# A change to a kernel

A Trainium2 kernel in raw Bass. Each change is traced through the code before it is run; then its result is given, and at the end why.

## The inputs

The reference program's inputs, by name, type and shape:

~~~text
x: float32 [16, 256, 320]
ctx_2048: float32 [16, 256, 512]
fside_S_0: float32 [256]
L0_xattn_Wq: float32 [320, 320]
L0_xattn_Wk: float32 [512, 320]
L0_xattn_Wv: float32 [512, 320]
L0_xattn_Wk_ip: float32 [512, 320]
L0_xattn_Wv_ip: float32 [512, 320]
L0_xattn_Wout: float32 [320, 320]
L0_xattn_bout: float32 [320]
L1_xattn_W_q: float32 [320, 320]
L1_xattn_W_k: float32 [512, 320]
L1_xattn_W_v: float32 [512, 320]
L1_xattn_W_k_ip: float32 [512, 320]
L1_xattn_W_v_ip: float32 [512, 320]
L1_xattn_W_out: float32 [320, 320]
L1_xattn_b_out: float32 [320]
~~~

## The kernel

This version passes the check below.

~~~python
from contextlib import ExitStack
import concourse.bass as bass
from concourse import mybir
F32 = mybir.dt.float32
F32R = mybir.dt.float32r
BF16 = mybir.dt.bfloat16
ALU = mybir.AluOpType
ACT = mybir.ActivationFunctionType
AX = mybir.AxisListType
B, S, C, CD, H, D = 16, 256, 320, 512, 20, 16
T = 256
HG = 4
SLOT = 32
CC = [(0, 107), (107, 107), (214, 106)]
MT = [(0, 128), (128, 128), (256, 64)]
KC = CD // 128
Q_PARTS = (0, 0, 0, 1, 1, 2)
K_PARTS = (0, 1, 2, 0, 1, 0)
KQ = 16 * len(Q_PARTS)
NATK = KQ
TRK = KQ + 4
LEAD = 11
SCALE = float(D) ** -0.5
EPS = 1e-12
class Plan:
    ENGINES = ("sync", "gpsimd", "scalar", "vector", "tensor")
    def __init__(self, per):
        self.ops = {e: [] for e in self.ENGINES}
        self.count, self.at, self.seen = {}, {}, {e: {} for e in self.ENGINES}
        self.period, self.per = -1, per
        self.starts = {}
    def start(self, period):
        self.period = period
        self.starts[period] = dict(self.count)
    def op(self, eng, fn, need=(), done=None, step=1):
        waits = []
        for label in need:
            if label is None:
                continue
            if label not in self.at:
                idx = label[1][0] if isinstance(label[1], tuple) else label[1]
                assert idx < 0, label
                continue
            kind, value = self.at[label]
            if self.seen[eng].get(kind, 0) < value:
                self.seen[eng][kind] = value
                waits.append((kind, value))
        if done is not None:
            kind, idx = done
            self.count[kind] = self.count.get(kind, 0) + step
            self.at[done] = (kind, self.count[kind])
            self.at[(kind.rstrip("01"), idx)] = (kind, self.count[kind])
            done = kind
        self.ops[eng].append((self.period, tuple(waits), fn, done, step))
    def same(self, p, q, grow):
        for e in self.ENGINES:
            a = [o for o in self.ops[e] if o[0] == p]
            b = [o for o in self.ops[e] if o[0] == q]
            if len(a) != len(b):
                return False
            for x, y in zip(a, b):
                if x[3] != y[3] or [w[0] for w in x[1]] != [w[0] for w in y[1]]:
                    return False
                if any(v + (q - p) * grow.get(k, 0) != w for (k, v), (_, w) in zip(x[1], y[1])):
                    return False
        return True
    def emit(self, nc, ctx):
        last = max(self.starts)
        first = None
        for f in range(1, last):
            grow = {k: self.starts[f + 1].get(k, 0) - self.starts[f].get(k, 0) for k in self.count}
            ends = [p for p in range(f + 1, last) if all(self.same(f, q, grow) for q in range(f + 1, p + 1))]
            if ends:
                first, end = f, ends[-1]
                break
        assert first is not None and end - first >= 4, (first, last)
        sems = {k: ctx.enter_context(nc.semaphore("s_" + k)) for k in self.count}
        block = ctx.enter_context(nc.Block())
        def run(eng, period, i):
            for p, waits, fn, done, step in self.ops[eng[0]]:
                if p != period:
                    continue
                for k, v in waits:
                    eng[1].wait_ge(sems[k], v if i is None else v + i * grow[k])
                ins = fn(eng[1], (lambda b: b) if i is None else (lambda b: b + i * self.per))
                if done is not None:
                    ins.then_inc(sems[done], step)
        def program(name, e):
            for p in range(-1, first):
                run((name, e), p, None)
            if any(o[0] == first for o in self.ops[name]):
                with e.Fori(0, end - first + 1) as i:
                    run((name, e), first, i)
            for p in range(end + 1, last + 2):
                run((name, e), p, None)
        @block.sync
        def _(e):
            program("sync", e)
            for k, v in self.count.items():
                if k.startswith("store"):
                    e.wait_ge(sems[k], v)
        @block.gpsimd
        def _(e):
            program("gpsimd", e)
        @block.scalar
        def _(e):
            program("scalar", e)
        @block.vector
        def _(e):
            program("vector", e)
        @block.tensor
        def _(e):
            program("tensor", e)
def xattn_layer(nc, ctx, first_layer, x_nat, x_t, ctx_t, mask, wq, wk, wv, wki, wvi, wout, bias,
                ident_h, sel_h, kmask_h, vmask_h, parts_h, y_nat, y_t):
    NT = 77 if first_layer else T - 4
    NI = T - NT
    L0 = first_layer
    def sb(name, shape, dt=F32):
        return ctx.enter_context(nc.sbuf_tensor(name + ("_0" if L0 else "_1"), shape, dt))
    def bank(name):
        return ctx.enter_context(nc.psum_tensor(name + ("_0" if L0 else "_1"), [128, 512], F32))
    WQ = sb("WQ", [128, 3, C])
    WO = sb("WO", [128, 3, C])
    WK, WKI, WV, WVI = (sb(n, [128, KC, C]) for n in ("WK", "WKI", "WV", "WVI"))
    BIAS = sb("BIAS", [128, C])
    IDENT = sb("IDENT", [128, 128])
    MASK = sb("MASK", [128, 2])
    XT = sb("XT", [128, 2, 3, S])
    CT = sb("CT", [128, 2, KC, T])
    XN = sb("XN", [128, 2, 2, C])
    QKF = sb("QKF", [128, 3, 2 * S])
    RES = sb("RES", [128, 2 * S])
    PARTS = sb("PARTS", [128, 3, 3, 2 * S], BF16)
    QS = sb("QS", [TRK, 2, H, S], BF16)
    KS = sb("KS", [TRK, 2, H, T], BF16)
    MX = sb("MX", [128, 2, 2, 8])
    NH = sb("NH", [8, 2, 2, S], BF16)
    NP = 8
    P = sb("P", [128, NP, 2 * S])
    PVS = sb("PVS", [128, 2 * S])
    ON = sb("ON", [128, 2, 2 if L0 else 1, 2, H * SLOT])
    HS = sb("HS", [128, 2, C])
    HT = sb("HT", [128, 3, S])
    Y = sb("Y", [128, 2, C])
    XB = sb("XB", [128, 2, C])
    R1 = sb("R1", [128, 2, 2, H])
    VB = sb("VB", [128, 2, 2, H, SLOT])
    if L0:
        VA = sb("VA", [NT, 2, H, SLOT])
        CZ = sb("CZ", [128, KC, 128])
        IPONE = sb("IPONE", [128, H])
        G0 = sb("G0", [NT, T])
        TPM = sb("TPM", [128, 4, 2])
        TP = sb("TP", [128, 2, NT])
        TPN = sb("TPN", [128, 2, NT])
        TPT = sb("TPT", [NT, S])
        SN = sb("SN", [128, 2, 2, NI])
        ST = sb("ST", [128, 2, 2 * S])
        TMP = sb("TMP", [128, 2, 2, NI])
        TA = sb("TA", [128, 2, 2 * S])
        YT = sb("YT", [128, 3, S])
    else:
        GH = sb("GH", [128, 2, 4, 128], F32R)
        GL = sb("GL", [128, 2, 3, 128], F32R)
        NS = 4
        PH = sb("PH", [128, NS, 2 * S], F32R)
        PM = sb("PM", [128, NS, 2 * S])
        E21 = sb("E21", [128, SLOT])
        ONES = sb("ONES", [128, 128])
        ZP = sb("ZP", [128, 2, 2 * S])
        ZS = sb("ZS", [128, NP, S])
        SQ = sb("SQ", [128, KC, 4])
        CIP = sb("CIP", [128, KC, 80])
        RN = sb("RN", [128, 3, 4])
        RNI = sb("RNI", [128, 2, 4])
        KMASK = sb("KMASK", [128, 8, 4])
        KBD = sb("KBD", [128, 3, 8, 4])
        VMASK = sb("VMASK", [80, C])
        VIP = sb("VIP", [80, 2, C])
        SC = sb("SC", [128, 2, 2, 80])
        HALF = sb("HALF", [128, 2, H])
        NRM = sb("NRM", [128, 4, 2, H])
        FU = sb("FU", [128, 6, 2, 80])
        FM = sb("FM", [128, 4, 2, H])
        PT = sb("PT", [80, S])
    NAT = [bank(f"NAT{k}") for k in range(2)]
    TR = [bank(f"TR{k}") for k in range(2)]
    PV = bank("PV")
    n_misc = 3 if L0 else 2
    MISC = [bank(f"MISC{k}") for k in range(n_misc)]
    if not L0:
        GP = bank("GP")
    pl = Plan(2)
    op = pl.op
    qk_bank = {}
    misc_state = {"n": 0, "last": [None] * n_misc}
    def misc():
        k = misc_state["n"] % n_misc
        misc_state["n"] += 1
        return k, misc_state["last"][k]
    def free_after(k, label):
        misc_state["last"][k] = label
    def setup():
        n_w = 0
        def load(dst, src):
            op("sync", lambda e, bx: e.dma_start(dst, src), done=("w", 0), step=16)
        for c, (c0, cn) in enumerate(CC):
            load(WQ[0:cn, c, :], wq[c0:c0 + cn, :])
            load(WO[0:cn, c, :], wout[c0:c0 + cn, :])
        for w_sb, w_dr in ((WK, wk), (WKI, wki), (WV, wv), (WVI, wvi)):
            load(w_sb[:, :, :], w_dr.rearrange("(k p) n -> p k n", p=128))
        load(BIAS[:, :], bias)
        load(IDENT[:, :], ident_h)
        load(MASK[:, :], mask)
        for par in range(2):
            load(KS[KQ:TRK, par, :, :], sel_h)
        if not L0:
            load(KMASK[:, :, :], kmask_h)
            load(VMASK[:, :], vmask_h)
        ms = lambda ap, v: op("vector", lambda e, bx: e.memset(ap, v), done=("init", 0))
        ms(QS[KQ:TRK, :, :, :], 0.0)
        ms(VB[:, :, :, :, :], 0.0)
        if L0:
            ms(VA[:, :, :, :], 0.0)
            op("vector", lambda e, bx: e.memset(VA[:, :, :, D:D + 1], 1.0), need=[("init", 0)], done=("init", 0))
            ms(G0[:, :], 0.0)
            ms(CZ[:, :, :], 0.0)
            load(IPONE[:, :], vmask_h)
            op("vector", lambda e, bx: e.tensor_copy(VB[:, :, 0, :, D], IPONE[:, :].unsqueeze(1).broadcast_to([128, 2, H])),
               need=[("w", 0), ("init", 0)], done=("init", 0))
            op("vector", lambda e, bx: e.memset(VB[:, :, 1, :, D:D + 1], 1.0), need=[("init", 0)], done=("init", 0))
        else:
            ms(KS[0:KQ, :, :, NT:T], 0.0)
            ms(GH[:, :, :, :].bitcast(F32), 0.0)
            ms(GL[:, :, :, :].bitcast(F32), 0.0)
            ms(E21[:, :], 0.0)
            ms(ONES[:, :], 1.0)
            ms(HALF[:, :, :], 0.5)
            ms(KBD[:, :, :, :], 0.0)
            op("vector", lambda e, bx: e.memset(E21[:, 21:22], 1.0), need=[("init", 0)], done=("init", 0))
            op("vector", lambda e, bx: e.memset(VB[:, :, 0, :, D:D + 1], 1.0), done=("init", 0))
            op("vector", lambda e, bx: e.memset(VB[0:NT - 128, :, 1, :, D:D + 1], 1.0), done=("init", 0))
        op("tensor", lambda e, bx: e.transpose(MISC[0][:, 0:128], IDENT[:, :], IDENT[:, :]),
           need=[("w", 0), ("init", 0)], done=("warm", 0))
    READY = [("w", 0), ("init", 0)]
    def loads(b):
        p = b % 2
        for c, (c0, cn) in enumerate(CC):
            op("sync", lambda e, bx, c=c, c0=c0, cn=cn: e.dma_start(XT[0:cn, p, c, :], x_t[bx(b), c0:c0 + cn, :]),
               need=[("qk", (b - 2, 2))], done=(f"ld{p}", b), step=16)
        op("sync", lambda e, bx: e.dma_start(CT[:, p, :, :], ctx_t[bx(b)].rearrange("(k q) t -> q k t", q=128)),
           need=[("ctlast", b - 2), ("ctpool", b - 2)], done=(f"ld{p}", b), step=16)
    def load_residual(b):
        p = b % 2
        op("sync", lambda e, bx: e.dma_start(XN[:, p, :, :], x_nat[bx(b)].rearrange("(a q) c -> q a c", q=128)),
           need=[("xb", b - 2)], done=(f"xn{p}", b), step=16)
    def group(out, pairs, need, done=None):
        for n, (lhs, rhs) in enumerate(pairs):
            op("tensor", lambda e, bx, n=n, lhs=lhs, rhs=rhs: e.matmul(
                out, lhs, rhs, start=(n == 0), stop=(n == len(pairs) - 1)),
               need=need if n == 0 else (), done=done if n == len(pairs) - 1 else None)
    def project_q(b, m):
        p, (m0, mn) = b % 2, MT[m]
        qk_bank[m], last = misc()
        group(MISC[qk_bank[m]][0:mn, 0:S], [(WQ[0:cn, c, m0:m0 + mn], XT[0:cn, p, c, :]) for c, (_, cn) in enumerate(CC)],
              READY + [("ld", b), last])
        free_after(qk_bank[m], ("qkh", (b, m)))
    def project_k(b, m):
        p, (m0, mn), k = b % 2, MT[m], qk_bank[m]
        group(MISC[k][0:mn, S:S + NT], [(WK[:, c, m0:m0 + mn], CT[:, p, c, 0:NT]) for c in range(KC)], ())
        group(MISC[k][0:mn, S + NT:S + T], [(WKI[:, c, m0:m0 + mn], CT[:, p, c, NT:T]) for c in range(KC)], (),
              ("qk", (b, m)))
        op("scalar", lambda e, bx: e.copy(QKF[0:mn, m, :], MISC[k][0:mn, :]),
           need=[("qk", (b, m)), ("parts", (b - 1, m)), ("qkfread", b - 1)], done=("qkf", (b, m)))
        op("scalar", lambda e, bx: e.copy(PARTS[0:mn, m, 0, :], MISC[k][0:mn, :]),
           need=[("spill", b - 1)], done=("qkh", (b, m)))
        op("gpsimd", lambda e, bx: e.tensor_tensor(RES[0:mn, :], QKF[0:mn, m, :], PARTS[0:mn, m, 0, :], ALU.subtract),
           need=[("qkh", (b, m)), ("parts", (b, m - 1) if m else (b - 1, 2))], done=("split", (b, m)))
    def split_rest(b, m):
        mn = MT[m][1]
        op("scalar", lambda e, bx: e.copy(PARTS[0:mn, m, 1, :], RES[0:mn, :]), need=[("split", (b, m))], done=("split2", (b, m)))
        op("gpsimd", lambda e, bx: e.tensor_tensor(PARTS[0:mn, m, 2, :], RES[0:mn, :], PARTS[0:mn, m, 1, :], ALU.subtract),
           need=[("split2", (b, m))], done=("parts", (b, m)))
    def spill_parts(b):
        p = b % 2
        for m, (m0, mn) in enumerate(MT):
            for qk in range(2):
                op("sync", lambda e, bx, m=m, m0=m0, mn=mn, qk=qk: e.dma_start(
                    parts_h[p, qk, :, m0:m0 + mn, :].rearrange("j r t -> r j t"),
                    PARTS[0:mn, m, :, qk * S:(qk + 1) * S]),
                   need=[("parts", (b, m)), ("stack", b - 2)], done=("spill", b), step=16)
    def stack_parts(b):
        p = b % 2
        for r in range(len(Q_PARTS)):
            for qk, dst, parts, n in ((0, QS, Q_PARTS, S), (1, KS, K_PARTS, T if L0 else NT)):
                op("sync", lambda e, bx, r=r, qk=qk, dst=dst, parts=parts, n=n: e.dma_start(
                    dst[16 * r:16 * r + 16, p, :, 0:n],
                    parts_h[p, qk, parts[r], :, 0:n].rearrange("(h d) t -> d h t", d=D)),
                   need=[("spill", b), ("trans", 20 * (b - 2) + 19)] + READY, done=(f"stack{p}", b), step=16)
    def project_v(b, which):
        p = b % 2
        k, last = misc()
        tag = ("vmm", (b, which))
        need = READY + [("ld", b), last] + ([("cz", b)] if L0 else [])
        if L0:
            lhs, w, n, dst = {
                0: (lambda c: CT[:, p, c, 0:NT], WV, NT, VA[:, p, :, 0:D]),
                1: (lambda c: CZ[:, c, :], WVI, 128, VB[:, p, 0, :, 0:D]),
                2: (lambda c: CT[:, p, c, 128:T], WVI, 128, VB[:, p, 1, :, 0:D]),
            }[which]
        else:
            lhs, w, n, dst = {
                0: (lambda c: CT[:, p, c, 0:128], WV, 128, VB[:, p, 0, :, 0:D]),
                1: (lambda c: CT[:, p, c, 128:NT], WV, NT - 128, VB[0:NT - 128, p, 1, :, 0:D]),
            }[which]
        group(MISC[k][0:n, 0:C], [(lhs(c), w[:, c, :]) for c in range(KC)], need, tag)
        src = MISC[k][0:n, 0:C].rearrange("p (h d) -> p h d", d=D)
        op("scalar", lambda e, bx: e.copy(dst, src), need=[tag, ("pv", (b - 2, 4))] + READY, done=("v", b))
        pl.at[("vs", (b, which))] = pl.at[("v", b)]
        free_after(k, ("vs", (b, which)))
        if which == (2 if L0 else 1):
            pl.at[("ctlast", b)] = pl.at[tag]
    def clear_text(b):
        op("gpsimd", lambda e, bx: e.tensor_copy(CZ[:, :, NT:128], CT[:, b % 2, :, NT:128]),
           need=READY + [("ld", b), ("ctlast", b - 1)], done=("cz", b))
        pl.at[("ctpool", b)] = pl.at[("cz", b)]
    def text_logits(b):
        k, last = misc()
        for a in range(2):
            group(MISC[k][:, a * NT:(a + 1) * NT],
                  [(QKF[0:mn, m, a * 128:(a + 1) * 128], QKF[0:mn, m, S:S + NT]) for m, (_, mn) in enumerate(MT)],
                  [("qkf", (b, 2)), last], ("tl", b))
        pl.at[("qkfread", b)] = pl.at[("tl", b)]
        lg = MISC[k][:, 0:2 * NT].rearrange("p (a t) -> p a t", a=2)
        op("vector", lambda e, bx: e.tensor_reduce(TPM[:, 0, :], lg, AX.X, ALU.max, negate=True),
           need=[("tl", b), ("tpn", b - 1)], done=("tmax", b))
        op("vector", lambda e, bx: e.tensor_scalar(TPM[:, 1, :], TPM[:, 0, :], SCALE, None, ALU.mult),
           need=[("tmax", b), ("texp", b - 1)], done=("tbias", b))
        for a in range(2):
            op("scalar", lambda e, bx, a=a: e.activation(TP[:, a, :], MISC[k][:, a * NT:(a + 1) * NT], ACT.Exp,
                                                         bias=TPM[:, 1, a:a + 1], scale=SCALE,
                                                         accum_out=TPM[:, 2, a:a + 1]),
               need=[("tbias", b), ("tpn", b - 1)], done=("texp", b))
        free_after(k, ("texp", b))
        op("vector", lambda e, bx: e.reciprocal(TPM[:, 3, :], TPM[:, 2, :]), need=[("texp", b), ("tpn", b - 1)], done=("trz", b))
        op("vector", lambda e, bx: e.tensor_tensor(TPN[:, :, :], TP[:, :, :],
                                                   TPM[:, 3, :].unsqueeze(2).broadcast_to([128, 2, NT]), ALU.mult),
           need=[("trz", b), ("tpt", b - 1)], done=("tpn", b))
    def gram_text_ip(b):
        k, last = misc()
        group(MISC[k][0:NT, 0:NI], [(CT[:, b % 2, c, 0:NT], CT[:, b % 2, c, NT:T]) for c in range(KC)],
              READY + [("ld", b), last], ("g0", b))
        op("scalar", lambda e, bx: e.mul(G0[:, NT:T], MISC[k][0:NT, 0:NI], 0.5),
           need=[("g0", b), ("stmm", b - 1)] + READY, done=("g0s", b))
        free_after(k, ("g0s", b))
    def probs_t(b):
        k, last = misc()
        for a in range(2):
            op("tensor", lambda e, bx, a=a: e.transpose(MISC[k][0:NT, a * 128:(a + 1) * 128], TPN[:, a, :], IDENT[:, :]),
               need=[("tpn", b), last], done=("tpt", b))
        op("scalar", lambda e, bx: e.copy(TPT[:, :], MISC[k][0:NT, 0:S]), need=[("tpt", b), ("stmm", b - 1)], done=("tpts", b))
        free_after(k, ("tpts", b))
    def sem_natural(b):
        k, last = misc()
        for a in range(2):
            group(MISC[k][:, a * NI:(a + 1) * NI], [(TPT[:, a * 128:(a + 1) * 128], G0[:, NT:T])],
                  [("tpts", b), ("g0s", b), last], ("snmm", b))
        op("scalar", lambda e, bx: e.copy(SN[:, b % 2, :, :], MISC[k][:, 0:2 * NI].rearrange("p (a t) -> p a t", a=2)),
           need=[("snmm", b), ("max", 20 * (b - 2) + 19)], done=("sn", b))
        free_after(k, ("sn", b))
    def sem_transposed(b):
        k, last = misc()
        for a in range(2):
            group(MISC[k][:, a * S:(a + 1) * S], [(G0[:, a * 128:(a + 1) * 128], TPT[:, :])], [last], ("stmm", b))
        op("scalar", lambda e, bx: e.copy(ST[:, b % 2, :], MISC[k][:, :]),
           need=[("stmm", b), ("sadd", 20 * (b - 2) + 19)], done=("st", b))
        free_after(k, ("st", b))
    def gram(b, which):
        p = b % 2
        k, last = misc()
        need = READY + [("ld", b), last]
        if which == 0:
            group(MISC[k][:, 0:128], [(CT[:, p, c, 0:128], CT[:, p, c, 0:128]) for c in range(KC)], need)
            group(MISC[k][:, 128:132], [(CT[:, p, c, 0:128], CT[:, p, c, NT:T]) for c in range(KC)], (), ("gr", (b, 0)))
            jobs = [(0, slice(0, 128), MISC[k][:, 0:128])]
            n, c0, tt = 128, 128, 0
        else:
            n, c0, tt = NT - 128, NT, 1
            group(MISC[k][0:n, 0:T], [(CT[:, p, c, 128:NT], CT[:, p, c, :]) for c in range(KC)], need, ("gr", (b, 1)))
            jobs = [(1, slice(0, 128), MISC[k][0:n, 0:128]), (2, slice(0, n), MISC[k][0:n, 128:NT])]
        op("scalar", lambda e, bx: e.copy(VB[0:n, p, tt, :, D + 1:D + 5],
                                          MISC[k][0:n, c0:c0 + 4].unsqueeze(1).broadcast_to([n, H, 4])),
           need=[("gr", (b, which)), ("pv", (b - 2, 4))] + READY, done=("vc", b))
        for blk, cols, src in jobs:
            op("scalar", lambda e, bx, blk=blk, cols=cols, src=src: e.copy(GH[0:n, p, blk, cols], src),
               need=[("gpmm", 20 * (b - 2) + 19)], done=("gh", b))
        for blk, cols, src in jobs:
            op("vector", lambda e, bx, blk=blk, cols=cols, src=src: e.tensor_tensor(
                GL[0:n, p, blk, cols], src, GH[0:n, p, blk, cols].bitcast(F32), ALU.subtract),
               need=[("gh", b), ("gpmm", 20 * (b - 2) + 19)], done=("gl", b))
        pl.at[("gl", (b, which))] = pl.at[("gl", b)]
        free_after(k, ("gl", (b, which)))
    def gram_mirror(b):
        p, n = b % 2, NT - 128
        k, last = misc()
        op("tensor", lambda e, bx: e.transpose(MISC[k][:, 0:n], GH[0:n, p, 1, :].bitcast(F32), IDENT[0:n, 0:n]),
           need=[("gh", b), last], done=("g12", b))
        op("scalar", lambda e, bx: e.copy(GH[:, p, 3, 0:n], MISC[k][:, 0:n]),
           need=[("g12", b), ("gpmm", 20 * (b - 2) + 19)], done=("g12s", b))
        op("vector", lambda e, bx: e.tensor_scalar(GL[0:n, p, 1, :], GL[0:n, p, 1, :].bitcast(F32), 2.0, None, ALU.mult),
           need=[("gl", b)], done=("gl2", b))
        free_after(k, ("g12s", b))
    def ip_copies(b):
        p = b % 2
        ipc = CT[:, p, :, NT:T]
        op("gpsimd", lambda e, bx: e.tensor_tensor(SQ[:, :, :], ipc, ipc, ALU.mult),
           need=READY + [("ld", b), ("rnmm", b - 1)], done=("cip", b))
        op("gpsimd", lambda e, bx: e.tensor_copy(CIP[:, :, :].rearrange("p k (h n) -> p k h n", n=4),
                                                 ipc.unsqueeze(2).broadcast_to([128, KC, H, 4])),
           need=[("vipmm", b - 1)], done=("cip", b))
        pl.at[("ctpool", b)] = pl.at[("cip", b)]
    def ip_values(b):
        k, last = misc()
        group(MISC[k][0:80, 0:C], [(CIP[:, c, :], WVI[:, c, :]) for c in range(KC)], [("cip", b), last], ("vipmm", b))
        op("vector", lambda e, bx: e.tensor_tensor(VIP[:, b % 2, :], MISC[k][0:80, 0:C], VMASK[:, :], ALU.mult),
           need=READY + [("vipmm", b), ("ipmm", (b - 2, 1))], done=("vip", b))
        free_after(k, ("vip", b))
    def ip_norms(b):
        k, last = misc()
        group(MISC[k][:, 0:4], [(ONES[:, :], SQ[:, c, :]) for c in range(KC)], [("cip", b), last], ("rnmm", b))
        op("vector", lambda e, bx: e.tensor_copy(RN[:, 0, :], MISC[k][:, 0:4]), need=[("rnmm", b), ("rn", (b - 1, 1))], done=("rn", (b, 0)))
        free_after(k, ("rn", (b, 0)))
        op("gpsimd", lambda e, bx: e.tensor_tensor(RN[:, 1, :], RN[:, 0, :], HALF[:, 0, 0:4], ALU.pow),
           need=READY + [("rn", (b, 0)), ("rn", (b - 1, 2))], done=("rn1", b))
    def invert_ip_norms(b):
        op("vector", lambda e, bx: e.tensor_scalar(RN[:, 2, :], RN[:, 1, :], EPS, None, ALU.max),
           need=[("rn1", b), ("rn", (b - 1, 2))], done=("rn", (b, 1)))
        op("vector", lambda e, bx: e.reciprocal(RNI[:, b % 2, :], RN[:, 2, :]), need=[("rn", (b, 1)), ("fu", (b - 2, 0))], done=("rn", (b, 2)))
    def ip_keys(b):
        op("vector", lambda e, bx: e.tensor_tensor(
            KBD[:, 0:2, :, :], KMASK[:, :, :].unsqueeze(1).broadcast_to([128, 2, 8, 4]),
            QKF[:, 0:2, S + NT:S + T].unsqueeze(2).broadcast_to([128, 2, 8, 4]), ALU.mult),
           need=READY + [("qkf", (b, 2)), ("scmm", b - 1)], done=("kbd", b))
        op("vector", lambda e, bx: e.tensor_tensor(
            KBD[0:64, 2, :, :], KMASK[0:64, :, :], QKF[0:64, 2, S + NT:S + T].unsqueeze(1).broadcast_to([64, 8, 4]),
            ALU.mult), done=("kbd", b))
    def ip_scores(b):
        k, last = misc()
        for a in range(2):
            for m, (_, mn) in enumerate(MT):
                w = mn // 4
                group(MISC[k][:, a * 80 + m * 32:a * 80 + m * 32 + w],
                      [(QKF[0:mn, m, a * 128:(a + 1) * 128], KBD[0:mn, m, 0:w // 4, :])],
                      [("kbd", b), last], ("scmm", b))
        pl.at[("qkfread", b)] = pl.at[("scmm", b)]
        op("vector", lambda e, bx: e.tensor_scalar(SC[:, b % 2, :, :], MISC[k][:, 0:160].rearrange("p (a n) -> p a n", a=2),
                                                   SCALE, None, ALU.mult),
           need=[("scmm", b), ("fu", (b - 2, 1))], done=("sc", b))
        free_after(k, ("sc", b))
    def maxima(s):
        b, h = divmod(s, H)
        p, k, gp, j = b % 2, s % 2, (s // HG) % 2, h % HG
        for a in range(2):
            op("tensor", lambda e, bx, a=a: e.matmul(
                NAT[k][:, a * T:(a + 1) * T], QS[0:NATK, p, h, a * 128:(a + 1) * 128], KS[0:NATK, p, h, :],
                start=True, stop=True),
               need=READY + [("stack", b), ("max", s - 2)], done=("nat", s))
        v = NAT[k][:, :].rearrange("p (a t) -> p a t", a=2)
        op("vector", lambda e, bx: e.tensor_reduce(MX[:, gp, :, j], v[:, :, 0:NT], AX.X, ALU.max),
           need=[("nat", s), ("mxt", s // HG - 2)] + ([("sn", b), ("max", s - 2)] if L0 else []),
           done=None if L0 else ("max", s))
        if L0:
            for a in range(2):
                op("vector", lambda e, bx, a=a: e.tensor_tensor_reduce(
                    TMP[:, k, a, :], v[:, a, NT:T], SN[:, p, a, :], 1.0, -3.0e38, ALU.add, ALU.max,
                    MX[:, gp, a, HG + j:HG + j + 1]), done=("max", s))
    def max_rows(g):
        b, hg = divmod(g, H // HG)
        gp, p = g % 2, b % 2
        w = 8 if L0 else 4
        if L0:
            k, last = misc()
            rows = MISC[k][0:w, 0:S]
        else:
            rows, last = PV[0:w, S:2 * S], ("nm", g - 1)
        for a in range(2):
            op("tensor", lambda e, bx, a=a: e.transpose(rows[:, a * 128:(a + 1) * 128], MX[:, gp, a, 0:w], IDENT[:, :]),
               need=[("max", HG * g + HG - 1), last], done=("mxt", g))
        op("scalar", lambda e, bx: e.mul(NH[0:w, gp, 0, :], rows, -1.0),
           need=[("mxt", g), ("mrow", g - 2)], done=("nh", g))
        op("vector", lambda e, bx: e.scalar_tensor_tensor(NH[0:w, gp, 1, :], rows, -1.0, NH[0:w, gp, 0, :],
                                                          ALU.mult, ALU.subtract),
           need=[("nh", g)], done=("nm", g))
        if L0:
            free_after(k, ("nm", g))
        for part in range(2):
            for grp in range(w // HG):
                r = KQ + 2 * part + grp
                op("sync", lambda e, bx, part=part, grp=grp, r=r: e.dma_start(
                    QS[r:r + 1, p, HG * hg:HG * hg + HG, :], NH[HG * grp:HG * grp + HG, gp, part, :]),
                   need=READY + [("nm", g), ("trans", HG * (g - 10) + 3)], done=(f"mrow{gp}", g), step=16)
    def exponentials(s):
        b, h = divmod(s, H)
        p, k = b % 2, s % 2
        for a in range(2):
            op("tensor", lambda e, bx, a=a: e.matmul(
                TR[k][:, a * S:(a + 1) * S], KS[0:TRK, p, h, a * 128:(a + 1) * 128], QS[0:TRK, p, h, :],
                start=True, stop=True),
               need=READY + [("stack", b), ("mrow", s // HG), ("sadd" if L0 else "exp", s - 2)], done=("trans", s))
        if L0:
            op("vector", lambda e, bx: e.tensor_tensor(TA[:, k, :], TR[k][:, :], ST[:, p, :], ALU.add),
               need=[("trans", s), ("st", b), ("exp", s - 2)], done=("sadd", s))
        op("scalar", lambda e, bx: e.activation(P[:, s % NP, :], TA[:, k, :] if L0 else TR[k][:, :], ACT.Exp, scale=SCALE),
           need=[("sadd" if L0 else "trans", s), ("pv", divmod((s - NP) // HG, H // HG))],
           done=("exp", s))
    def split_exponentials(s):
        r, k = s % NP, s % NS
        op("scalar", lambda e, bx: e.copy(PH[:, k, :], P[:, r, :]), need=[("exp", s), ("gpmm", s - NS)], done=("ph", s))
    def multipliers(s):
        r, k = s % NP, s % NS
        op("vector", lambda e, bx: e.scalar_tensor_tensor(
            PM[:, k, :], P[:, r, :], 2.0, PH[:, k, :].bitcast(F32), ALU.mult, ALU.subtract),
           need=[("ph", s), ("zp", s - NS)], done=("pm", s))
    def quadratic(s):
        b, h = divmod(s, H)
        p, k = b % 2, s % NS
        n2 = NT - 128
        p0, p1 = PH[:, k, 0:S], PH[0:n2, k, S:2 * S]
        group(GP[:, 0:S], [(GH[:, p, 0, :], p0), (GL[:, p, 0, :], p0), (GH[0:n2, p, 1, :], p1), (GL[0:n2, p, 1, :], p1)],
              [("gl2", b), ("g12s", b),
               ("zp", s - 1) if s else ("ph", 0)])
        group(GP[:, S:2 * S], [(GH[:, p, 3, :], p0), (GH[0:n2, p, 2, :], p1), (GL[0:n2, p, 2, :], p1)], (), ("gpmm", s))
        op("vector", lambda e, bx: e.tensor_tensor(ZP[:, s % 2, :], GP[:, :], PM[:, k, :], ALU.mult),
           need=[("gpmm", s), ("pm", s), ("zs", s - 2)], done=("zp", s))
        op("gpsimd", lambda e, bx: e.tensor_tensor(ZS[:, s % NP, :], ZP[:, s % 2, 0:S], ZP[:, s % 2, S:2 * S], ALU.add),
           need=[("zp", s), ("pv", divmod((s - NP) // HG, H // HG))], done=("zs", s))
    def weighted_sums(g):
        b, hg = divmod(g, H // HG)
        p = b % 2
        lab = ("pv", (b, hg))
        need = [("exp", HG * g + HG - 1), ("v", b), ("pvs", g - 1)]
        rounds = []
        if L0:
            rounds.append([(PV[SLOT * j:SLOT * (j + 1), 0:S], VA[:, p, HG * hg + j, :], P[0:NT, (HG * g + j) % NP, 0:S], True, True)
                           for j in range(HG)])
            for tt in range(2):
                rounds.append([(PV[SLOT * j:SLOT * (j + 1), S:2 * S], VB[:, p, tt, HG * hg + j, :],
                                P[:, (HG * g + j) % NP, tt * S:(tt + 1) * S], tt == 0, tt == 1) for j in range(HG)])
        else:
            need.append(("vc", b))
            need.append(("zs", HG * g + HG - 1))
            for tt in range(2):
                rounds.append([(PV[SLOT * j:SLOT * (j + 1), 0:S], VB[:, p, tt, HG * hg + j, :],
                                P[:, (HG * g + j) % NP, tt * S:(tt + 1) * S], tt == 0, False) for j in range(HG)])
            rounds.append([(PV[SLOT * j:SLOT * (j + 1), 0:S], E21[:, :], ZS[:, (HG * g + j) % NP, :], False, True)
                           for j in range(HG)])
        flat = [x for r in rounds for x in r]
        for n, (out, lhs, rhs, st, sp) in enumerate(flat):
            op("tensor", lambda e, bx, out=out, lhs=lhs, rhs=rhs, st=st, sp=sp: e.matmul(out, lhs, rhs, start=st, stop=sp),
               need=need if n == 0 else (), done=lab if n == len(flat) - 1 else None)
        w = 2 * S if L0 else S
        op("scalar", lambda e, bx: e.copy(PVS[:, 0:w], PV[:, 0:w]), need=[lab, ("ont", g - 1)], done=("pvs", g))
    def to_natural(g):
        b, hg = divmod(g, H // HG)
        k, last = misc()
        n = 4 if L0 else 2
        for a in range(n):
            op("tensor", lambda e, bx, a=a: e.transpose(MISC[k][:, a * 128:(a + 1) * 128], PVS[:, a * 128:(a + 1) * 128], IDENT[:, :]),
               need=[("pvs", g), last], done=("ont", g))
        op("scalar", lambda e, bx: e.copy(
            ON[:, b % 2, 0:n // 2, :, 128 * hg:128 * (hg + 1)],
            MISC[k][:, 0:n * 128].rearrange("p (v a n) -> p v a n", v=n // 2, a=2)),
           need=[("ont", g), ("hs", b - 2)], done=("on", g))
        free_after(k, ("on", g))
    def on_view(b, v):
        return ON[:, b % 2, v, :, :].rearrange("p a (h s) -> p a h s", s=SLOT)
    def residual(b):
        op("gpsimd", lambda e, bx: e.tensor_tensor(XB[:, :, :], XN[:, b % 2, :, :],
                                                   BIAS[:, :].unsqueeze(1).broadcast_to([128, 2, C]), ALU.add),
           need=READY + [("xn", b), ("y", (b - 1, 1))], done=("xb", b))
    HSV = HS[:, :, :].rearrange("p a (h d) -> p a h d", d=D)
    def combine_l0(b):
        A_, B_ = on_view(b, 0), on_view(b, 1)
        g = 5 * b + 4
        op("vector", lambda e, bx: e.reciprocal(R1[:, 0, :, :], A_[:, :, :, D]), need=[("on", g), ("hs", b - 1)], done=("cmb", (b, 0)))
        op("vector", lambda e, bx: e.reciprocal(R1[:, 1, :, :], B_[:, :, :, D]), done=("cmb", (b, 1)))
        for a in range(2):
            op("vector", lambda e, bx, a=a: e.tensor_scalar(R1[:, 1, a, :], R1[:, 1, a, :], MASK[:, a:a + 1], None, ALU.mult),
               need=READY + [("cmb", (b, 1))], done=("cmb", (b, 2)))
        bc = lambda v: R1[:, v, :, :].unsqueeze(3).broadcast_to([128, 2, H, D])
        for v, X in enumerate((A_, B_)):
            op("gpsimd", lambda e, bx, v=v, X=X: e.tensor_tensor(X[:, :, :, 0:D], X[:, :, :, 0:D], bc(v), ALU.mult),
               need=[("cmb", (b, 2))], done=("cmb", (b, 3)))
        op("gpsimd", lambda e, bx: e.tensor_tensor(HSV, A_[:, :, :, 0:D], B_[:, :, :, 0:D], ALU.add),
           need=[("cmb", (b, 3)), ("hst", (b - 1, 1))], done=("hs", b))
    def combine_l1(b, stage):
        A_ = on_view(b, 0)
        g = 5 * b + 4
        V = lambda fn, need=(), done=None: op("vector", fn, need=need, done=done) if stage == now[0] else None
        q = b % 2
        now = [0]
        rz = R1[:, 0, :, :]
        V(lambda e, bx: e.reciprocal(rz, A_[:, :, :, D]), [("on", g), ("hs", b - 1), ("fu", (b - 1, 0))], ("cmb", (b, 0)))
        V(lambda e, bx: e.tensor_scalar(NRM[:, 0, :, :], A_[:, :, :, D + 5], 0.0, None, ALU.max), [("nrm", b - 1)], ("cmb", (b, 1)))
        if stage == 0:
          op("gpsimd", lambda e, bx: e.tensor_tensor(NRM[:, 1, :, :], NRM[:, 0, :, :], HALF[:, :, :], ALU.pow),
           need=READY + [("cmb", (b, 1)), ("cmb", (b - 1, 2))], done=("nrm", b))
        now[0] = 1
        V(lambda e, bx: e.tensor_tensor(NRM[:, 2, :, :], NRM[:, 1, :, :], rz, ALU.mult), [("nrm", b), ("cmb", (b - 1, 3))], ("cmb", (b, 2)))
        V(lambda e, bx: e.tensor_scalar(NRM[:, 2, :, :], NRM[:, 2, :, :], EPS, None, ALU.max), [("cmb", (b, 2))], ("cmb", (b, 3)))
        V(lambda e, bx: e.reciprocal(NRM[:, 3, :, :], NRM[:, 2, :, :]), [("cmb", (b, 3)), ("cmb", (b - 1, 5))], ("cmb", (b, 4)))
        V(lambda e, bx: e.scalar_tensor_tensor(NRM[:, 3, :, :], NRM[:, 3, :, :], 0.5, rz, ALU.mult, ALU.mult), [("cmb", (b, 4))], ("cmb", (b, 5)))
        F = lambda i: FU[:, i, :, :].rearrange("p a (h n) -> p a h n", n=4)
        V(lambda e, bx: e.tensor_tensor(F(0), A_[:, :, :, D + 1:D + 5], NRM[:, 3, :, :].unsqueeze(3).broadcast_to([128, 2, H, 4]), ALU.mult),
          [("cmb", (b, 5)), ("fu", (b - 1, 0))], ("f1", b))
        V(lambda e, bx: e.tensor_tensor(FU[:, 1, :, :].rearrange("p a (h n) -> p (a h) n", n=4),
                                        FU[:, 0, :, :].rearrange("p a (h n) -> p (a h) n", n=4),
                                        RNI[:, q, :].unsqueeze(1).broadcast_to([128, 2 * H, 4]), ALU.mult),
          [("f1", b), ("rn", (b, 2)), ("fu", (b - 1, 1))], ("fu", (b, 0)))
        V(lambda e, bx: e.tensor_tensor(FU[:, 2, :, :], FU[:, 1, :, :], SC[:, q, :, :], ALU.add), [("fu", (b, 0)), ("sc", b), ("fu", (b - 1, 2))], ("fu", (b, 1)))
        V(lambda e, bx: e.tensor_reduce(FM[:, 0, :, :], F(2), AX.X, ALU.max), [("fu", (b, 1)), ("fu", (b - 1, 2))], ("f2", b))
        V(lambda e, bx: e.tensor_tensor(F(3), F(2), FM[:, 0, :, :].unsqueeze(3).broadcast_to([128, 2, H, 4]), ALU.subtract),
          [("f2", b), ("fexp", b - 1)], ("fu", (b, 2)))
        if stage == 1:
          op("scalar", lambda e, bx: e.activation(FU[:, 4, :, :], FU[:, 3, :, :], ACT.Exp), need=[("fu", (b, 2)), ("fu", (b - 1, 4))], done=("fexp", b))
        now[0] = 2
        V(lambda e, bx: e.tensor_reduce(FM[:, 1, :, :], F(4), AX.X, ALU.add), [("fexp", b), ("fu", (b - 1, 3))], ("f3", b))
        V(lambda e, bx: e.reciprocal(FM[:, 2, :, :], FM[:, 1, :, :]), [("f3", b), ("fu", (b - 1, 3))], ("f4", b))
        for a in range(2):
            V(lambda e, bx, a=a: e.tensor_scalar(FM[:, 3, a, :], FM[:, 2, a, :], MASK[:, a:a + 1], None, ALU.mult),
              READY + [("f4", b), ("fu", (b - 1, 4))], ("fu", (b, 3)))
        V(lambda e, bx: e.tensor_tensor(F(5), F(4), FM[:, 3, :, :].unsqueeze(3).broadcast_to([128, 2, H, 4]), ALU.mult),
          [("fu", (b, 3)), ("ptt", b - 1)], ("fu", (b, 4)))
        V(lambda e, bx: e.tensor_tensor(HSV, A_[:, :, :, 0:D], rz.unsqueeze(3).broadcast_to([128, 2, H, D]), ALU.mult),
          [("hst", (b - 1, 1))], ("tx", b))
    def ip_probs_t(b):
        k, last = misc()
        for a in range(2):
            op("tensor", lambda e, bx, a=a: e.transpose(MISC[k][0:80, a * 128:(a + 1) * 128], FU[:, 5, a, :], IDENT[:, :]),
               need=[("fu", (b, 4)), last], done=("ptt", b))
        op("scalar", lambda e, bx: e.copy(PT[:, :], MISC[k][0:80, 0:S]), need=[("ptt", b), ("ipmm", (b - 1, 1))], done=("pt", b))
        free_after(k, ("pt", b))
    def ip_out(b, a):
        k, last = misc()
        group(MISC[k][:, 0:C], [(PT[:, a * 128:(a + 1) * 128], VIP[:, b % 2, :])], [("pt", b), ("vip", b), last], ("ipmm", (b, a)))
        op("vector", lambda e, bx: e.tensor_tensor(HS[:, a, :], HS[:, a, :], MISC[k][:, 0:C], ALU.add),
           need=[("ipmm", (b, a)), ("tx", b)], done=("hs", b))
        pl.at[("hsa", (b, a))] = pl.at[("hs", b)]
        free_after(k, ("hsa", (b, a)))
    def hs_t(b, a):
        k, last = misc()
        for c, (c0, cn) in enumerate(CC):
            op("tensor", lambda e, bx, c=c, c0=c0, cn=cn: e.transpose(MISC[k][0:cn, c * 128:(c + 1) * 128], HS[:, a, c0:c0 + cn], IDENT[:, :]),
               need=[("hs", b), last], done=("hst", (b, a)))
        src = MISC[k][0:106, 0:384].rearrange("p (c q) -> p c q", c=3)
        op("scalar", lambda e, bx: e.copy(HT[0:106, :, a * 128:(a + 1) * 128], src),
           need=[("hst", (b, a)), ("omm", (b - 1, 1))], done=("ht", (b, a)))
        op("scalar", lambda e, bx: e.copy(HT[96:107, 0:2, a * 128:(a + 1) * 128],
                                          MISC[k][96:107, 0:256].rearrange("p (c q) -> p c q", c=2)),
           need=[("ht", (b, a))], done=("ht2", (b, a)))
        free_after(k, ("ht2", (b, a)))
    def project_out(b, a):
        k, last = misc()
        group(MISC[k][:, 0:C], [(HT[0:cn, c, a * 128:(a + 1) * 128], WO[0:cn, c, :]) for c, (_, cn) in enumerate(CC)],
              [("ht2", (b, a)), last], ("omm", (b, a)))
        op("vector", lambda e, bx: e.tensor_tensor(Y[:, a, :], MISC[k][:, 0:C], XB[:, a, :], ALU.add),
           need=[("omm", (b, a)), ("xb", b), ("store", b - 1)] + ([("ytt", (b - 1, 1))] if L0 else []), done=("y", (b, a)))
        free_after(k, ("y", (b, a)))
        if a == 1:
            op("sync", lambda e, bx: e.dma_start(y_nat[bx(b)].rearrange("(a q) c -> q a c", q=128), Y[:, :, :]),
               need=[("y", (b, 1))], done=("store", b), step=16)
    def y_transposed(b, a):
        k, last = misc()
        for c, (c0, cn) in enumerate(CC):
            op("tensor", lambda e, bx, c=c, c0=c0, cn=cn: e.transpose(MISC[k][0:cn, c * 128:(c + 1) * 128], Y[:, a, c0:c0 + cn], IDENT[:, :]),
               need=[("y", (b, a)), last], done=("ytt", (b, a)))
        op("scalar", lambda e, bx: e.copy(YT[0:106, :, a * 128:(a + 1) * 128], MISC[k][0:106, 0:384].rearrange("p (c q) -> p c q", c=3)),
           need=[("ytt", (b, a)), ("storet", b - 1)], done=("yt", (b, a)))
        op("scalar", lambda e, bx: e.copy(YT[96:107, 0:2, a * 128:(a + 1) * 128], MISC[k][96:107, 0:256].rearrange("p (c q) -> p c q", c=2)),
           need=[("yt", (b, a))], done=("yt2", (b, a)))
        free_after(k, ("yt2", (b, a)))
        if a == 1:
            for c, (c0, cn) in enumerate(CC):
                op("sync", lambda e, bx, c=c, c0=c0, cn=cn: e.dma_start(y_t[bx(b), c0:c0 + cn, :], YT[0:cn, c, :]),
                   need=[("yt2", (b, 1))], done=("storet", b), step=16)
    agenda = {}
    def at(slot, fn, *args):
        agenda.setdefault(slot, []).append((fn, args))
    for b in range(B):
        base = H * (b - 1)
        at(base - 13, loads, b)
        for m, (q, k) in enumerate(((-6, -5), (-4, -2), (-1, 0)) if L0 else ((-10, -8), (-4, -3), (-2, 0))):
            at(base + q, project_q, b, m)
            at(base + k, project_k, b, m)
            at(base + k + L0, split_rest, b, m)
        at(base + 1, spill_parts, b)
        at(base + 2, stack_parts, b)
        if L0:
            at(base, clear_text, b)
            at(base + 2, text_logits, b)
            at(base + 3, gram_text_ip, b)
            at(base + 4, project_v, b, 0)
            at(base + 5, probs_t, b)
            at(base + 6, sem_natural, b)
            at(base + 6, sem_transposed, b)
            at(base + 8, project_v, b, 1)
            at(base + 10, project_v, b, 2)
        else:
            at(base, ip_copies, b)
            at(base + 4, gram, b, 0)
            at(base + 5, gram, b, 1)
            at(base + 6, project_v, b, 0)
            at(base + 7, gram_mirror, b)
            at(base + 8, project_v, b, 1)
            at(base + 8, ip_keys, b)
            at(base + 8, ip_norms, b)
            at(base + 11, invert_ip_norms, b)
            at(base + 11, ip_scores, b)
            at(base + 14, ip_values, b)
        base = H * b
        for s in range(base, base + H):
            at(s - LEAD, maxima, s)
            at(s, exponentials, s)
            if not L0:
                at(s, split_exponentials, s)
                at(s + 1, multipliers, s)
                at(s + 2, quadratic, s)
        for hg in range(H // HG):
            g = b * (H // HG) + hg
            at(HG * g + HG - LEAD + 1, max_rows, g)
            at(HG * g + HG + (1 if L0 else 3), weighted_sums, g)
            at(HG * g + HG + (3 if L0 else 5), to_natural, g)
        base += H
        at(base - 4, load_residual, b)
        at(base + (2 if L0 else 3), residual, b)
        if L0:
            at(base + 4, combine_l0, b)
            at(base + 7, hs_t, b, 0)
            at(base + 7, hs_t, b, 1)
            at(base + 11, project_out, b, 0)
            at(base + 12, project_out, b, 1)
            at(base + 14, y_transposed, b, 0)
            at(base + 15, y_transposed, b, 1)
        else:
            at(base + 7, combine_l1, b, 0)
            at(base + 10, combine_l1, b, 1)
            at(base + 11, combine_l1, b, 2)
            at(base + 12, ip_probs_t, b)
            at(base + 13, ip_out, b, 0)
            at(base + 13, ip_out, b, 1)
            at(base + 14, hs_t, b, 0)
            at(base + 14, hs_t, b, 1)
            at(base + 21, project_out, b, 0)
            at(base + 22, project_out, b, 1)
    setup()
    rank = {maxima: 0, max_rows: 1, exponentials: 2, split_exponentials: 2, multipliers: 1.5, quadratic: 3, weighted_sums: 4, to_natural: 5, project_k: 4.5}
    for slot in sorted(agenda):
        if slot >= 0 and slot % (2 * H) == 0:
            pl.start(slot // (2 * H))
        for fn, args in sorted(agenda[slot], key=lambda x: rank.get(x[0], 6)):
            fn(*args)
    assert misc_state["n"] // B * 2 % n_misc == 0 and 2 * H % NP == 0
    pl.emit(nc, ctx)
def build(nc, a, out):
    x1 = nc.dram_tensor("x1", (B, S, C), F32, kind="Internal").ap()
    x1_t = nc.dram_tensor("x1_t", (B, C, S), F32, kind="Internal").ap()
    parts = nc.dram_tensor("qk_parts", (2, 2, 3, C, S), BF16, kind="Internal").ap()
    with ExitStack() as ctx:
        xattn_layer(nc, ctx, True, a["x"], a["x_t"], a["ctx_t"], a["mask"],
                    a["L0_xattn_Wq"], a["L0_xattn_Wk"], a["L0_xattn_Wv"], a["L0_xattn_Wk_ip"], a["L0_xattn_Wv_ip"],
                    a["L0_xattn_Wout"], a["bias0"], a["ident"], a["sel0"], None, a["ip_rows"], parts, x1, x1_t)
    with ExitStack() as ctx:
        xattn_layer(nc, ctx, False, x1, x1_t, a["ctx_t"], a["mask"],
                    a["L1_xattn_W_q"], a["L1_xattn_W_k"], a["L1_xattn_W_v"], a["L1_xattn_W_k_ip"], a["L1_xattn_W_v_ip"],
                    a["L1_xattn_W_out"], a["bias1"], a["ident"], a["sel1"], a["kmask"], a["vmask"], parts, out, None)
def kernel(**inputs):
    import numpy as np
    import ml_dtypes
    import concourse.bacc as _bacc
    from concourse.bass_utils import run_bass_kernel_spmd as _run
    arr = {k: np.ascontiguousarray(v) for k, v in inputs.items()}
    ctx2048 = arr.pop("ctx_2048")
    arr["x_t"] = np.ascontiguousarray(arr["x"].transpose(0, 2, 1))
    arr["ctx_t"] = np.ascontiguousarray(ctx2048.transpose(0, 2, 1))
    arr["bias0"] = np.ascontiguousarray(np.broadcast_to(arr.pop("L0_xattn_bout"), (128, C)))
    arr["bias1"] = np.ascontiguousarray(np.broadcast_to(arr.pop("L1_xattn_b_out"), (128, C)))
    arr["ident"] = np.eye(128, dtype=np.float32)
    for n, nt in ((0, 77), (1, T - 4)):
        s = np.zeros((4, H, T), np.float32)
        s[0::2, :, :nt] = 1
        if n == 0:
            s[1::2, :, nt:] = 1
        arr[f"sel{n}"] = s.astype(ml_dtypes.bfloat16)
    arr["ip_rows"] = np.repeat((np.arange(128) >= 77).astype(np.float32)[:, None], H, axis=1)
    arr["mask"] = np.ascontiguousarray(arr.pop("fside_S_0").reshape(2, 128).T)
    arr["kmask"] = np.ascontiguousarray(np.repeat((np.arange(128)[:, None] // D == np.arange(8)[None, :])
                                                  .astype(np.float32)[:, :, None], 4, axis=2))
    arr["vmask"] = (np.arange(80)[:, None] // 4 == np.arange(C)[None, :] // D).astype(np.float32)
    nc = _bacc.Bacc("TRN2", target_bir_lowering=False, num_devices=1)
    arrays, args = {}, {}
    for name, v in arr.items():
        arrays[f"in_{name}"] = v
        args[name] = nc.dram_tensor(f"in_{name}", v.shape, mybir.dt.from_np(v.dtype), kind="ExternalInput").ap()
    out = nc.dram_tensor("out_0", (B, S, C), F32, kind="ExternalOutput").ap()
    build(nc, args, out)
    r = _run(nc, [arrays], core_ids=[0])
    return r.results[0]["out_0"]
~~~

## The check

Each version is built for the chip and then run in the instruction-level simulator with its race detector on. The run must end, and the outputs must be finite and agree with the reference within bounds. A version can fail by a data race, a semaphore race, a deadlock, NaN or inf, wrong values, a read of memory that it has not written, or a refusal by the build. The simulator fills memory that was never written with NaN and refuses most reads of bytes that still belong to an earlier tile.

## Change 1, to the kernel above

~~~diff
--- before.py
+++ after.py
@@ -489,17 +489,25 @@
                need=[("max", HG * g + HG - 1), last], done=("mxt", g))
         op("scalar", lambda e, bx: e.mul(NH[0:w, gp, 0, :], rows, -1.0),
            need=[("mxt", g), ("mrow", g - 2)], done=("nh", g))
+        nh_rows[g % 2] = rows
+        if L0:
+            free_after(k, ("nm", g))
+            pl.at[("nm", g)] = ("nm", g + 1)
+    def max_rows_low(g):
+        b, hg = divmod(g, H // HG)
+        gp, p = g % 2, b % 2
+        w = 8 if L0 else 4
+        rows = nh_rows[gp]
         op("vector", lambda e, bx: e.scalar_tensor_tensor(NH[0:w, gp, 1, :], rows, -1.0, NH[0:w, gp, 0, :],
                                                           ALU.mult, ALU.subtract),
            need=[("nh", g)], done=("nm", g))
-        if L0:
-            free_after(k, ("nm", g))
         for part in range(2):
             for grp in range(w // HG):
                 r = KQ + 2 * part + grp
                 op("sync", lambda e, bx, part=part, grp=grp, r=r: e.dma_start(
                     QS[r:r + 1, p, HG * hg:HG * hg + HG, :], NH[HG * grp:HG * grp + HG, gp, part, :]),
                    need=READY + [("nm", g), ("trans", HG * (g - 10) + 3)], done=(f"mrow{gp}", g), step=16)
+    nh_rows = {}
     def exponentials(s):
         b, h = divmod(s, H)
         p, k = b % 2, s % 2
@@ -693,7 +701,7 @@
         for m, (q, k) in enumerate(((-6, -5), (-4, -2), (-1, 0)) if L0 else ((-10, -8), (-4, -3), (-2, 0))):
             at(base + q, project_q, b, m)
             at(base + k, project_k, b, m)
-            at(base + k + L0, split_rest, b, m)
+            at(base + k + 1, split_rest, b, m)
         at(base + 1, spill_parts, b)
         at(base + 2, stack_parts, b)
         if L0:
@@ -729,6 +737,7 @@
         for hg in range(H // HG):
             g = b * (H // HG) + hg
             at(HG * g + HG - LEAD + 1, max_rows, g)
+            at(HG * g + HG - LEAD + 2, max_rows_low, g)
             at(HG * g + HG + (1 if L0 else 3), weighted_sums, g)
             at(HG * g + HG + (3 if L0 else 5), to_natural, g)
         base += H
~~~

### Trace

1. Hunks in order.
   - `max_rows`: the vector `scalar_tensor_tensor` (increments `nm`, reads `rows`, writes `NH[..., 1, :]`) and the `mrow` DMAs move into a new `max_rows_low`. In L0 the bank is freed on `("nm", g)`, with the label preset to `("nm", g + 1)`. `nh_rows` carries the PSUM view.
   - `split_rest` now sits at `base + k + 1` in both layers. L0 had that already, so only L1 moves.
   - `max_rows_low` is put at slot `HG * g + HG - LEAD + 2` = 4g-5, one after `max_rows` at 4g-6. It has no entry in `rank`, so it gets 6.

2. Is the preset value right? `nm` is counted once per g with step 1, so g gives g+1. The later `op(..., done=("nm", g))` writes the same pair. Value correct; what remains is that a tensor wait may now be placed before the instruction that meets it.

3. `nh_rows` and `NH`. `nh_rows[g % 2]` is written at 4g-6 and read at 4g-5; the next overwrite is at 4g+2. `NH[..., 1, :]` of g-2 is protected because `nh` waits `("mrow", g - 2)` and the vector waits `("nh", g)`. `exponentials` needs `mrow` at slot 4g, five slots later. These hold.

4. L1 `split_rest` one slot later. Its slots become base-7, -2 and +1; `spill_parts` is also at base+1, rank 6. `split_rest` was appended earlier in the same iteration, so label `("parts", (b, 2))` exists. For m=1, `project_k` at -3 names `("parts", (b, 0))`, made at -7; for m=2, at 0, it names `("parts", (b, 1))`, made at -2. All labels are resolved in time.

5. L0 misc banks: three, rotating. Does a third allocation after `max_rows` fall before `max_rows_low`, so that the tensor queue waits for `nm` early? Slots mod 20:
   - Max at 2: `text_logits` (2), `to_natural` (3, rank 5), then the low half (iteration n) before `gram_text_ip` (iteration n+1). The reuse comes after.
   - Max at 6: `sem_natural`, `sem_transposed`, then `to_natural` at 7 takes the same bank. The tensor waits for `nm` ahead of the low half. Vector entries before the low half are the `max` and `sadd` of slot 7, whose `nat` and `trans` come at ranks 0 and 2, before the wait; `hs_t` adds no vector instruction. The vector still reaches `nm`, so this one is slow but live.
   - Max at 10: `project_v(…, 2)` at 10, `to_natural` at 11, then rank 6 of slot 11 decides.

6. Rank 6 of slot 11 with numbers, first trip. g=9 gives `max_rows` at slot 30 and `max_rows_low` at 31. Bank k goes to `max_rows(9)`, k+1 to `project_v(2, 2)` (base 20, +10), k+2 to `to_natural(6)` (4·6+7=31, rank 5). `project_out(0, 0)` is at base 20 + 11 = 31. It was appended in iteration b=0, while `max_rows_low(9)` was appended in iteration b=1. Both have rank 6 and `sorted` is stable, so `project_out(0, 0)` is issued first and takes k+3, which is bank k.

7. Its waits. The tensor group has `[("ht2", (b, a)), last]` with `last` = `("nm", 9)`, so it waits `nm` ≥ 10. Then the vector entry `Y[:, a, :]` has `need=[("omm", (b, a)), ...]`, and `omm` is raised by that same group's last matmul. `nm`'s tenth increment is the vector `scalar_tensor_tensor` of `max_rows_low(9)`, queued behind that Y add. Tensor waits for `nm`, vector waits for `omm`. The Trainium skill's PSUM page gives VectorE a strict FIFO queue, so the low half cannot overtake. Nothing else increments `nm`. The cycle closes on every schedule.

8. Could another path escape? A prior tensor wait with `seen` ≥ 10 would skip it, but only `("nm", 9)` gives 10, and it has not been awaited earlier. The old code placed the `nm` instruction at slot 30, rank 1, ahead of the Y add, so the same reuse was satisfied there.

9. L1, briefly. `rows` is in bank PV. `weighted_sums(g')` runs at slot 4g'+7, rank 4; the low half of g'+3 runs in that slot at rank 6. The matmuls write PV[:, 0:S] with no wait on that `nm`, and the vector read waits only for `nh`. Formerly the quadratic's wait for `zp` covered the read. That is a bank conflict on the same quadrant, but only in the second layer.

10. Ranking: the L0 cycle at slot 31 is certain and comes before any L1 instruction can run; the PV conflict lies behind it. The forecast is a deadlock between the tensor and vector queues in layer 0.

Verdict before the run: it deadlocks (chance of passing: 3 in 100).

### Result

The version deadlocked.

~~~text
DeadlockException: Deadlock detected!
simulate(): machine quiescent with 24 timeline(s) still parked — deadlock:
  Core 0: DVE waits for PE, PE waits for DVE.
  The program has branches, so an instruction said to be still to come may never run.
  Core 0: DVE is stuck at I-2198 (EventSemaphore, just before kernel.py:675): s_omm (Sem152) is 0 and must be >= 1. PE I-3937 (Matmult, kernel.py:260) would add 1, but comes 2 instructions after I-3935, where PE is stuck; 11 more instructions would add to it.
  Core 0: PE is stuck at I-3935 (Matmult, kernel.py:260): s_nm (Sem134) is 9 an
~~~

## Trying a fix

Step 6's unranked `max_rows_low` is the fault. PE waits at `s_nm` 9, before the group at line 260; DVE waits for `s_omm` 1 from I-3937. The message is cut after "9 an". Rank 1 keeps the delayed slot; step 9's PV reuse needs an `nm` wait.

~~~diff
--- before.py
+++ after.py
@@ -559,4 +559,6 @@
             need.append(("vc", b))
             need.append(("zs", HG * g + HG - 1))
+            if g + 3 < B * (H // HG):
+                need.append(("nm", g + 3))
             for tt in range(2):
                 rounds.append([(PV[SLOT * j:SLOT * (j + 1), 0:S], VB[:, p, tt, HG * hg + j, :],
@@ -764,5 +766,5 @@
             at(base + 22, project_out, b, 1)
     setup()
-    rank = {maxima: 0, max_rows: 1, exponentials: 2, split_exponentials: 2, multipliers: 1.5, quadratic: 3, weighted_sums: 4, to_natural: 5, project_k: 4.5}
+    rank = {maxima: 0, max_rows: 1, max_rows_low: 1, exponentials: 2, split_exponentials: 2, multipliers: 1.5, quadratic: 3, weighted_sums: 4, to_natural: 5, project_k: 4.5}
     for slot in sorted(agenda):
         if slot >= 0 and slot % (2 * H) == 0:
~~~

At rank 1 the low half precedes every possible third bank allocation: slots 6 and 14 modulo 20 hold two, the other `max_rows` slots fewer. Each `nm` wait then follows its producer. In layer 1, low half g+3 and `weighted_sums(g)` share slot 4g+7 at ranks 1 and 4, so the new label exists; the guard covers the last three groups. The remaining risks are period matching and a hidden race, both of which seem small. Chance of passing: 88 in 100.

The patched version passed the check.

The pass confirms that layer 0's cycle is gone and that the build accepts the new wait; the patched version was not run on a chip. The patch cures the deadlock by moving `max_rows_low` ahead in its slot, and keeps the one-slot delay. It gives up the low half's place behind `quadratic` and `weighted_sums`, and PV's matmuls now wait for its read. That hunk was not tested alone. The code shows no other place to mend.

## Why change 1 failed

The deciding rule is queue order in the code: a wait may be issued before the instruction that meets it only if that instruction's engine can get there first. The Trainium skill's PSUM page says that VectorE is strict FIFO and that matmuls start in program order, so a chip would hang too (chip not run). Before the change, `max_rows` issued the `nm` instruction itself at rank 1 and freed the bank only after it.

The trace in hindsight. The cause was reached. Steps 6 and 7 decided it: bank reuse at slot 31, the stable order, then the two waits; both hold. The result bears out step 5's reading that the reuse at slot 7 mod 20 is live, here at slot 27: `nm` reached 9, so the wait of `to_natural(5)` could be met. Step 5's list leaves out the `max_rows` slot 14 modulo 20: from slot 34 on, `project_q` and `y_transposed` follow `max_rows` there, and `to_natural` in the next slot takes the same bank ahead of the low half. The forecast does not change, because the cycle at slot 31 comes first.

Step 9's layer 1 fault was not reached in the failing run, so no run shows it. Its count holds: `weighted_sums(g')` and the low half of g'+3 both fall in slot 4g'+7, at ranks 4 and 6. Rank 1 alone would not have closed it, because the quadratic in that slot waits for a `zp` queued in the slot before. The patched version closes it with `need.append(("nm", g + 3))`: the PV matmuls wait for that read. The last three groups have no low half of g + 3 to wait for. No step rested on left-out lines or a guess.

To carry over. When a label is preset so that a wait can be issued before the instruction that increments it, find the next user of the freed bank and check whether the incrementing engine must first pass an instruction that needs that user's result.
